# A change to a kernel

A Trainium2 kernel in raw Bass. Each change is traced through the code before it is run; then its result is given, and at the end why.

## The inputs

From the reference program:

~~~python
kernel_name = 'mk_conv_attn_hybrid_d4_conv_nchw512_r4_86b449'
~~~

The reference program's inputs, by name, type and shape:

~~~text
x: float32 [16, 128, 32, 32]
L0_conv_conv_w: float32 [128, 8, 3, 3]
L0_conv_bn1_gamma: float32 [128]
L0_conv_bn1_beta: float32 [128]
L0_conv_bn2_gamma: float32 [128]
L0_conv_bn2_beta: float32 [128]
L0_conv_prelu_a: float32 [128]
L1_conv_w_qkv: float32 [384, 128]
L1_conv_w_dw: float32 [384, 1, 5, 5]
L1_conv_w_pw: float32 [48, 8, 8]
L1_conv_w_proj: float32 [128, 256]
L1_conv_bn_gamma: float32 [128]
L1_conv_bn_beta: float32 [128]
L2_attn_wq_s: float32 [128, 128]
L2_attn_wk_s: float32 [128, 128]
L2_attn_wv_r: float32 [128, 32]
L2_attn_wq_r: float32 [128, 128]
L2_attn_wk_ret: float32 [16, 16]
L2_attn_w_out: float32 [128, 128]
L2_ffn_router_w: float32 [11, 128]
L2_ffn_W1: float32 [6, 128, 341]
L2_ffn_b1: float32 [6, 341]
L2_ffn_W2: float32 [6, 341, 128]
L2_ffn_b2: float32 [6, 128]
L3_attn_Wq: float32 [128, 4096]
L3_attn_bq: float32 [4096]
L3_attn_Wk: float32 [128, 1024]
L3_attn_bk: float32 [1024]
L3_attn_Wv: float32 [128, 1024]
L3_attn_bv: float32 [1024]
L3_attn_Wo: float32 [1024, 128]
L3_attn_bo: float32 [128]
L3_ffn_gate_w: float32 [1, 128, 8]
L3_ffn_experts: float32 [8, 128, 128]
~~~

## The kernel

This version passes the check below. Parts that the changes do not touch are left out, as marked.

~~~python
from contextlib import ExitStack
import concourse.bass as bass
from concourse import mybir
F32 = mybir.dt.float32
BF16 = mybir.dt.bfloat16
ALU = mybir.AluOpType
ACT = mybir.ActivationFunctionType
AX = mybir.AxisListType
C = 128
B = 16
HW = 32
N = HW * HW
T = B * N
CH = 512
NCH = T // CH
EPS = 1e-5
class Chain:
    def __init__(self, eng, sem, base=0):
        self.eng, self.sem, self.base, self.n = eng, sem, base, 0
# ... lines 20 to 33 left out
    def sb(self, name, shape, dt=F32):
        return self.ctx.enter_context(self.nc.sbuf_tensor(f"{self.tag}_{name}", shape, dt))
    def ps(self, name, shape, dt=F32):
        return self.ctx.enter_context(self.nc.psum_tensor(f"{self.tag}_{name}", shape, dt))
    def sem(self, name):
        self.sems.append(self.nc.alloc_semaphore(f"{self.tag}_{name}"))
        return self.sems[-1]
# ... lines 41 to 54 left out
        s = m.sem("step")
# ... lines 56 to 69 left out
def rsqrt_eps(g, step, K, out, var, eps):
    n = out.shape[-1]
    step(g.tensor_scalar(out, var, float(eps), None, ALU.add))
    step(g.tensor_tensor(out, out, K["neghalf"][:, 0:n], ALU.pow))
def phase_conv(nc, K, D, X):
# ... lines 75 to 78 left out
    with Mem(nc, "conv") as m:
        Y = m.sb("Y", [C, T])
        stats = K["stats"]
        mv = m.sb("mv", [C, B, 2])
        gmask = m.sb("gmask", [C, C])
        sm = m.sb("small", [C, 20, B])
# ... lines 85 to 103 left out
        mask_ready = m.sem("mask_ready")
        img_ready = m.sem("img_ready")
# ... lines 106 to 126 stand in the diff
                    g.dma_start(par[:, i:i + 1], col(D["L0_conv_" + name])).then_inc(par_in, 16)
                g.dma_start(wrow[:, :], D["conv_w"]).then_inc(par_in, 16)
# ... lines 129 to 138 left out
                rsqrt_eps(g, step, K, RG, VG, EPS)
# ... lines 140 to 147 left out
                rsqrt_eps(g, step, K, S2, V2, EPS)
                g.sem_inc(s2_ready, 1)
            @block.tensor
            def _(pe):
# ... lines 152 to 157 left out
                with pe.Fori(0, B // 2) as i:
                    for u in range(2):
                        pe.wait_ge(img_ready, 2 * i + u + 1)
                        for h in range(2):
                            pe.wait_ge(acc_saved, 4 * i + 2 * u + h - 1 + 2)
# ... lines 163 to 169 left out
            def _(v):
# ... lines 171 to 193 left out
                step(v.tensor_scalar(C0, C0, -1.0, None, ALU.mult))
# ... lines 195 to 198 left out
                step(v.tensor_mul(RV, RG, RG))
# ... lines 200 to 206 left out
                step(v.tensor_scalar(A1, RG, S1, None, ALU.mult))
                step(v.tensor_scalar(BB1, C0, M1, S1, ALU.subtract, ALU.mult))
                step(v.tensor_scalar(BB1, BB1, B1v, None, ALU.add))
# ... lines 210 to 224 left out
                step(v.tensor_reduce(SW, wrow[:, :], AX.X, ALU.add, apply_absolute_value=True))
# ... lines 226 to 228 left out
                with v.Fori(0, NCH // 2) as i:
                    for h in range(2):
                        v.wait_ge(acc_saved, 2 * i + h + 1 + 2)
                        v.bn_stats(stats[:, bass.ds(2 * i + h, 1), :],
                                   Y[:, bass.ds((2 * i + h) * CH, CH)]).then_inc(stat_done, 1)
                v.wait_ge(stat_done, NCH)
                step(v.bn_aggr(csum[:, :], stats[:, :, :]))
# ... lines 236 to 238 left out
                v.wait_ge(s2_ready, 1)
                step(v.tensor_mul(S2, S2, SW))
# ... lines 241 to 262 stand in the diff
                a.activation(wtap[:, :, :], wtap[:, :, :], ACT.Sign).then_inc(act, 1)
                a.wait_ge(coef1_ready, 1)
                a.wait_ge(border_ready, 2)
                a.sem_inc(acc_saved, 2)
                def signs(b, u):
                    a.activation(img[u][:, 1:HW + 1, 1:HW + 1],
                                 X[:, bass.ds(b * N, N)].rearrange("c (y x) -> c y x", x=HW), ACT.Sign,
                                 bias=sm[:, 9, bass.ds(b, 1)], scale=sm[:, 8, bass.ds(b, 1)]).then_inc(img_ready, 1)
                def save(b, h):
                    a.wait_ge(acc_ready, 2 * b + h + 1)
                    a.copy(Y[:, bass.ds(b * N + h * CH, CH)], acc[h][:, :]).then_inc(acc_saved, 1)
                signs(0, 0)
                signs(1, 1)
                with a.Fori(0, B // 2 - 1) as i:
                    for u in range(2):
                        save(2 * i + u, 0)
                        save(2 * i + u, 1)
                        signs(2 * i + u + 2, u)
# ... lines 281 to 307 stand in the diff
PATTERN = ((0, 0), (0, 1), (0, 2), (0, 3))
# ... lines 309 to 319 left out
def tap_weights(w_dw):
# ... lines 321 to 325 left out
    for g, (gy, gx) in enumerate(PLACES):
        for t, (py, px) in enumerate(PATTERN):
            y, x = gy + py, gx + px
            if 0 <= y < 5 and 0 <= x < 5 and (y, x) not in seen:
                seen.add((y, x))
                out[t, :, :, :, g] = w[:, :, :, y, x].transpose(2, 0, 1)
    for s, (y, x) in enumerate(SINGLES):
        seen.add((y, x))
# ... lines 334 to 336 left out
def wait_if(eng, sem, value):
    if not isinstance(value, int) or value > 0:
        eng.wait_ge(sem, value)
def over_batches(eng, batch):
    batch(0, 0, 0)
    batch(1, 1, 0)
    with eng.Fori(1, B // 2 - 1) as i:
        for u in range(2):
            batch(2 * i + u, u, 0)
    batch(B - 2, 0, 0)
    batch(B - 1, 1, 1)
# ... lines 348 to 350 left out
        23: [("vk", "base")]}
# ... lines 352 to 358 stand in the diff
    for g in range(TAP_SLOTS):
        yield g, [s for s in SLOT.get(g, ()) if not (last if "base" in s else first)]
def phase_linatt(nc, K, D, X):
    with Mem(nc, "la") as m:
# ... lines 363 to 368 left out
        dwq = m.sb("dwq", [C, N])
# ... lines 370 to 376 left out
        agg = m.sb("agg", [C, 2, N])
        q_base = [m.sb(f"qb{u}", [C, N]) for u in range(2)]
        q_agg = m.sb("qa", [C, N])
# ... lines 380 to 384 left out
        rec = m.sb("rec", [C, CH])
# ... lines 386 to 391 stand in the diff
        tp = [bank[:, :].rearrange("p (r c) -> p r c", c=C) for bank in rb]
        nb = [m.ps(f"nb{u}", [C, CH]) for u in range(2)]
# ... lines 394 to 399 stand in the diff
        rep_in = {p: m.sem(f"rep_in{p}") for p in (1, 2)}
# ... lines 401 to 407 left out
        y_out = [m.sem("y_out0"), m.sem("y_out1")]
# ... lines 409 to 416 left out
        def acc_project(b):
            return 12 * b - 6 if not isinstance(b, int) or b else 0
        def acc_aggregate(b, last):
            return 12 * b + (6 if last else 12)
        def tp_base(b):
            return 10 * b - 4 if not isinstance(b, int) or b else 0
        def tp_aggregate(b, last):
            return 10 * b + (6 if last else 12)
        def vk_base(b):
# ... lines 426 to 434 stand in the diff
                sp.dma_start(dwt[:, :, :, :], D["w_taps"]).then_inc(w_in, 16)
                sp.dma_start(taps[:, :], D["w_qtaps"]).then_inc(w_in, 16)
                def replicate(b, u):
                    for p in (1, 2):
                        sp.wait_ge(acc_saved, 12 * b + 2 * p if not isinstance(b, int) or b else 2 * p + 2)
                        for j in range(4):
# ... lines 441 to 447 stand in the diff
                g.memset(pad[0][:, :, :], 0.0).then_inc(pad_zero, 1)
# ... lines 449 to 461 left out
                g.sem_inc(const_ready, 1)
                with g.Fori(0, B) as b:
                    for h in range(2):
                        g.wait_ge(y_saved, 2 * b + h + 1)
                        g.dma_start(D["proj"][:, bass.ds(b * N + h * CH, CH)], y[h][:, :]).then_inc(y_out[h], 16)
                g.wait_ge(y_out[0], 16 * B)
                g.wait_ge(y_out[1], 16 * B)
# ... lines 469 to 478 stand in the diff
                        if c == 3 and isinstance(b, int) and b == 1:
                            pe.wait_ge(vk_saved, 1)
                        pe.matmul(acc[(c + 2) % 4][:, :], wqkv[:, p, :], X[:, bass.ds(b * N + h * CH, CH)],
# ... lines 482 to 485 left out
                def four_taps(b, n, c, g, last):
                    p, h = c // 2 + 1, c % 2
                    if g == 0 and c < 2:
                        if h == 0:
                            pe.wait_ge(rep_in[1], 256 * b + 256)
                        wait_if(pe, acc_saved, n if last else n + c - 3)
                    if g == NF - 1 and c == 1:
                        pe.wait_ge(rep_in[2], 256 * b + 256)
                        wait_if(pe, acc_saved, n)
                        if not isinstance(b, int) or b:
# ... lines 496 to 521 left out
                def queries(b, n, last):
                    pe.wait_ge(tap_done, TAPS * b + TAPS)
                    wait_if(pe, y_saved, 2 * b)
                    for h in range(2):
                        pe.wait_ge(acc_saved, n + 1 + h)
# ... lines 527 to 530 left out
                def work(step, b, u, last, n_acc):
                    kind = step[0]
                    base = "base" in step
                    if kind == "tp":
# ... lines 535 to 537 left out
                        if c == 0:
                            pe.wait_ge(acc_saved, (acc_project(b) if base else acc_aggregate(b, last)) + 6)
# ... lines 540 to 548 left out
                    elif kind == "vk":
                        tiles = 9 if base else 8
                        n = tp_base(b) if base else tp_aggregate(b, last)
                        pe.wait_ge(acc_saved, n_acc + 2 if base else n_acc)
# ... lines 553 to 557 left out
                    elif kind == "den":
                        pe.wait_ge(vk_saved, vk_aggregate(b, last) + 1)
                        pe.wait_ge(acc_saved, n_acc)
# ... lines 561 to 566 left out
                    elif kind == "nr":
                        h = step[1]
                        pe.wait_ge(rec_ready, b + 1)
                        if h == 0:
                            pe.wait_ge(tp_saved, tp_aggregate(b, True) + 4 if last or isinstance(b, int) and b == B - 2
# ... lines 572 to 585 left out
                    else:
                        h = step[1]
                        pe.wait_ge(o_ready, 4 * b + 2 * h + 2)
                        pe.wait_ge(acc_saved, n_acc + 1)
                        if h == 1:
                            pe.wait_ge(y_saved, 2 * b + 1)
                        pe.matmul(yp[:, :], wproj[:, 0, :], o[0][:, :], start=True, stop=False)
                        pe.matmul(yp[:, :], wproj[:, 1, :], o[1][:, :], start=False, stop=True).then_inc(y_mm, 1)
# ... lines 594 to 599 stand in the diff
                    n = acc_aggregate(b, last)
                    for i, steps in slot_work(isinstance(b, int) and b == 0, last):
                        taps_at(b, n, i, last)
                        for step in steps:
                            work(step, b + 1 if "base" in step else b - 1, 1 - u, False, n)
                    queries(b, n, last)
                over_batches(pe, batch)
                for step in OUTPUTS:
                    work(step, B - 1, 1, True, acc_aggregate(B - 1, True) + 4)
# ... lines 609 to 614 stand in the diff
                step(v.tensor_tensor(pwt[:, :, :, :].rearrange("p a j c -> p (a j) c"),
                                     pwt[:, :, :, :].rearrange("p a j c -> p (a j) c"),
# ... lines 617 to 622 left out
                v.sem_inc(wagg_ready, 1)
                step(v.memset(densel[:, :, :], 0.0))
# ... lines 625 to 630 stand in the diff
                    if kind == "vk":
                        w, s = (u, 0) if base else (2, 1)
# ... lines 633 to 639 left out
                    elif kind == "den":
                        v.wait_ge(den_ready, b + 1)
                        v.tensor_scalar(rec[:, :], dp[:, :], EPS_ATT, None, ALU.add).then_inc(den_read, 1)
# ... lines 643 to 651 left out
                def tap(b, u, t):
# ... lines 653 to 657 left out
                    else:
                        v.wait_ge(tap_done, TAPS * b + t)
                        v.scalar_tensor_tensor(out, image, taps[:, t:t + 1], out, ALU.mult, ALU.add).then_inc(tap_done, 1)
                def statistics(b):
                    for h in range(2):
                        v.wait_ge(y_saved, 2 * b + h + 1)
                        v.bn_stats(stats[:, bass.ds(2 * b + h, 1), :], y[h][:, :]).then_inc(y_stat, 1)
                for step in BASE_STEPS:
                    work(step, 0, 0, False)
                def batch(b, u, last):
                    first = isinstance(b, int) and b == 0
                    t = 0
                    for i, steps in slot_work(first, last):
                        for t in range(t, t + TAPS_AT.get(i, 0)):
                            tap(b, u, t)
# ... lines 673 to 678 stand in the diff
                for step in OUTPUTS:
                    work(step, B - 1, 1, True)
# ... lines 681 to 686 stand in the diff
                    for c in range(6):
                        p, h = divmod(c, 2)
                        if h == 0 and (not isinstance(b, int) or b >= 2):
# ... lines 690 to 695 left out
                        a.copy(interior(u, p, 16 * h, 16), acc[(c + 2) % 4][:, :].rearrange("c (y x) -> c y x", x=HW)).then_inc(acc_saved, 1)
                def chunk(b, c, last):
# ... lines 698 to 700 left out
                    if part == 2:
                        a.activation(q_agg[:, cols], acc[h][:, :], ACT.Relu).then_inc(acc_saved, 1)
                    else:
                        if h == 0:
                            wait_if(a, tp_ready, tp_aggregate(b - 1, False) + 2 * part + 2 if not isinstance(b, int) or b else 0)
                        a.copy(agg[:, part, cols], acc[c][:, :]).then_inc(acc_saved, 1)
                def work(step, b, last):
                    if step[0] == "tp":
# ... lines 709 to 714 left out
                        if p == 1:
                            a.activation(kT[:, lo:hi, :], tp[c % 2][:, 0:hi - lo, :], ACT.Relu).then_inc(tp_saved, 1)
# ... lines 717 to 724 left out
                    elif step[0] == "y":
# ... lines 726 to 728 left out
                        wait_if(a, y_out[h], 16 * b)
# ... lines 730 to 733 left out
                def batch(b, u, last):
                    if not last:
                        project(b + 1, 1 - u)
                    for i, steps in slot_work(isinstance(b, int) and b == 0, last):
                        for c in DRAIN_AT.get(i, ()):
# ... lines 739 to 744 stand in the diff
                for step in OUTPUTS:
                    work(step, B - 1, True)
def phase_linatt_norm(nc, K, D, X):
    with Mem(nc, "lan") as m:
        y = [m.sb(f"y{u}", [C, 2 * N]) for u in range(2)]
# ... lines 750 to 755 left out
        lin_ready, sum_ready = m.sem("lin_ready"), m.sem("sum_ready")
        pool, vec = m.sem("pool"), m.sem("vec")
        W = 2 * N
        NT = T // W
        with nc.Block() as block:
            @block.sync
            def _(sp):
                def load(k, u):
                    sp.dma_start(y[u][:, :], D["proj"][:, bass.ds(k * W, W)]).then_inc(y_in[u], 16)
                load(0, 0)
                load(1, 1)
                with sp.Fori(1, NT // 2) as i:
                    for u in range(2):
                        sp.wait_ge(sum_ready, 2 * i + u - 1)
# ... lines 770 to 779 left out
            def _(v):
                step = Chain(v, vec)
                step(v.bn_aggr(mv[:, :], K["stats"][:, :, :]))
# ... lines 783 to 789 left out
                with v.Fori(0, NT // 2) as i:
                    for u in range(2):
                        v.wait_ge(lin_ready, 2 * i + u + 1)
                        xb = X[:, bass.ds((2 * i + u) * W, W)]
                        v.tensor_add(xb, xb, y[u][:, :]).then_inc(sum_ready, 1)
            @block.scalar
            def _(a):
                a.wait_ge(coef_ready, 1)
                with a.Fori(0, NT // 2) as i:
                    for u in range(2):
                        a.wait_ge(y_in[u], 16 * i + 16)
                        a.activation(y[u][:, :], y[u][:, :], ACT.Identity, bias=T0, scale=S).then_inc(lin_ready, 1)
def over(eng, total, step, r=2, peel=1):
# ... lines 803 to 811 left out
class LayerNorm:
    def __init__(self, m, K, X, r=2):
        self.K, self.X, self.r = K, X, r
# ... lines 815 to 824 left out
    def sync(self, sp, n, u):
        wait_if(sp, self.front_ready, n - self.r + 1)
        sp.dma_start(self.xs[u][:, :], self.X[:, bass.ds(n * CH, CH)]).then_inc(self.staged[u], 16)
# ... lines 828 to 850 left out
    def gpsimd(self, g, n, u):
        g.wait_ge(self.mv_ready, n + 1)
        wait_if(g, self.xt_ready, n - self.r + 1)
        rstd, shift = self.ab[u][:, 0, :], self.ab[u][:, 1, :]
        g.tensor_tensor(rstd, self.mv[u][:, :, 1], self.K["eps"][:, :], ALU.add).then_inc(self.gp, 1)
# ... lines 856 to 858 left out
        g.tensor_tensor(shift, self.mv[u][:, :, 0], rstd, ALU.mult).then_inc(self.gp, 1)
        g.wait_ge(self.gp, 3 * n + 3)
        g.tensor_tensor(shift, shift, self.K["negone"][:, :], ALU.mult).then_inc(self.ab_ready, 1)
    def scalar(self, a, n, u, used=None):
# ... lines 863 to 866 left out
        for r in range(4):
            last = a.activation(self.xt[u][:, r, :], self.front[u][:, r, :], ACT.Identity,
                                bias=self.ab[u][:, 1, r:r + 1], scale=self.ab[u][:, 0, r:r + 1])
# ... lines 870 to 882 left out
def phase_attn_prep(nc, K, D, X):
    R = 4
    with Mem(nc, "ap") as m:
# ... lines 886 to 903 left out
        with nc.Block() as block:
            @block.sync
            def _(sp):
# ... lines 907 to 909 left out
                def store(k, w, last):
# ... lines 911 to 914 left out
                    sp.dma_start(D["u"][:, bass.ds(4 * k, 4), :], us[w][:, :, :]).then_inc(u_out[w], 16)
                over(sp, NCH, store, R)
                for w in range(R):
                    sp.wait_ge(z_out[w], 16 * NCH // R)
                    sp.wait_ge(u_out[w], 16 * NCH // R)
# ... lines 920 to 930 left out
                def step(n, w, last):
                    ln.gpsimd(g, n, w % 2)
                    if not isinstance(n, int) or n > 1:
                        lows(n - 2, (w - 2) % R)
# ... lines 935 to 943 left out
                def step(n, u, last):
                    ln.tensor_back(pe, n, u)
                    if ahead(n):
                        ln.tensor_front(pe, n + 2, u)
                    pe.wait_ge(ln.saved, n + 1)
                    for z, w in enumerate((wq, wk)):
                        wait_if(pe, left1, 2 * n - 1 + z)
                        pe.matmul(pz[z][:, :], w[:, :], xc[u][:, :], start=True, stop=True).then_inc(z_ready, 1)
                    for h in range(2):
                        wait_if(pe, uv_saved, 2 * n - 1 + h)
                        for r in range(2):
                            k = 2 * h + r
                            done = pe.matmul(puv[h][:, r, :], xc[u][:, k * C:(k + 1) * C], wuv[:, :], start=True, stop=True)
                        done.then_inc(uv_ready, 1)
# ... lines 958 to 969 left out
                def step(n, w, last):
                    u = w % 2
                    wait_if(v, uv_ready, 2 * n - 2)
                    ln.vector_save(v, n, xc[u][:, :])
                    if not isinstance(n, int) or n > 0:
                        results(n - 1, (w - 1) % R)
                    if ahead(n):
                        ln.vector_stats(v, n + 2, u)
# ... lines 978 to 992 left out
            def _(a):
                def step(n, w, last):
                    if not isinstance(n, int) or n > 0:
                        mids(n - 1, (w - 1) % R)
                    if not last:
                        ln.scalar(a, n + 1, (w + 1) % 2)
                    if ahead(n, 3):
                        ln.sync(a, n + 3, (w + 1) % 2)
                    for z in range(2):
                        a.wait_ge(z_ready, 2 * n + z + 1)
                        wait_if(a, z_out[w], 16 // R * (n - w))
                        a.activation(part[w][:, z, 0, :], pz[z][:, :], ACT.Copy, scale=SCALE if z == 0 else 1.0).then_inc(high, 1)
# ... lines 1005 to 1025 left out
SUM_AT = (30, 14)
# ... lines 1027 to 1050 left out
def phase_attn(nc, K, D, X):
# ... lines 1052 to 1056 left out
    with Mem(nc, "at") as m:
# ... lines 1058 to 1061 left out
        sums = m.sb("sums", [C, 4, CH])
# ... lines 1063 to 1078 left out
        w_in, const_ready = m.sem("w_in"), m.sem("const_ready")
# ... lines 1080 to 1097 left out
        def side_at(b, what, last=False):
# ... lines 1099 to 1121 left out
        with nc.Block() as block:
            @block.sync
            def _(sp):
# ... lines 1125 to 1136 left out
                def values_of(b, u):
                    sp.dma_start(rvt[u][:, :, :], D["u"][:, bass.ds(8 * b, 8), C:C + RVW]).then_inc(rv_in[u], 16)
                def search_of(b, h):
                    sp.dma_start(ub[h][:, :, :], D["u"][:, bass.ds(8 * b + 4 * h, 4), 0:C]).then_inc(u_in[h], 16)
# ... lines 1141 to 1170 left out
            def _(g):
                for u in range(2):
                    g.memset(ko[u][KQ:KM, :, :], 1.0).then_inc(const_ready, 1)
                def pair(b, i):
# ... lines 1175 to 1177 left out
                    g.tensor_tensor(pairs[i % 2][:, :, :], P[a][:, :, :], P[a + 1][:, :, :], ALU.add).then_inc(pair_done, 1)
                def retrieve(b, h, part, tokens):
# ... lines 1180 to 1199 left out
                    elif part == 3:
                        g.wait_ge(e_ready, 2 * b + h + 1)
                        g.tensor_tensor(sm1[:, :], sim[:, :, 0], sim[:, :, 1], ALU.add).then_inc(esum_ready, 1)
# ... lines 1203 to 1230 left out
            def _(pe):
                pe.wait_ge(w_in, 16)
                pe.wait_ge(const_ready, 2)
                def fill(w, b, u, free, bank):
                    wait_if(pe, side_saved, free)
                    kind = w[0]
                    if kind == "max":
                        s, rest = divmod(w[1], 16)
# ... lines 1239 to 1260 left out
                def score(b, u, k, i):
                    g, j = divmod(k, 8)
                    half, quad = divmod(g, 2)
# ... lines 1264 to 1319 left out
            def _(v):
                def drain(w, b, u, at, bank):
# ... lines 1322 to 1356 left out
                    else:
                        xb = X[:, bass.ds((b - 1) * N + w[1] * CH, CH)]
# ... lines 1359 to 1383 left out
            def _(a):
# ... lines 1385 to 1393 left out
                def save(b, g, what):
                    half, quad = divmod(g, 2)
# ... lines 1396 to 1429 left out
def phase_norm(nc, K, X, Y, tag, tokens=None):
# ... lines 1431 to 1443 left out
                def step(n, u, last):
                    if tokens is None:
                        ln.scalar(a, n, u)
                        return
                    wait_if(a, tok_out[u], 16 // R * (n - u))
                    ln.scalar(a, n, u)
                    a.wait_ge(ln.xt_ready, n + 1)
                    a.dma_start(tokens[bass.ds(n * CH, CH), :].rearrange("(r p) c -> p r c", p=C), ln.xt[u][:, :, :])\
                     .then_inc(tok_out[u], 16)
# ... lines 1453 to 1458 left out
                def step(n, u, last):
                    ln.tensor_back(pe, n, u)
                    if ahead(n, R):
                        ln.tensor_front(pe, n + R, u)
# ... lines 1463 to 1467 left out
                def step(n, u, last):
                    ln.vector_save(v, n, Y[:, bass.ds(n * CH, CH)])
                    if ahead(n, R):
                        ln.vector_stats(v, n + R, u)
# ... lines 1472 to 1477 left out
FT = 16
# ... lines 1479 to 1575 left out
def phase_ffn(nc, K, D, X, Y, wcol, b2w):
    R = 4
    LEAD = 2
    with Mem(nc, "ff") as m:
# ... lines 1580 to 1589 left out
        with nc.Block() as block:
# ... lines 1591 to 1596 left out
            def _(pe):
                pe.wait_ge(w_in, 48)
                def up(b, j):
                    wait_if(pe, h_ready, ITEMS * b + j - R + 1)
                    half, f = divmod(j, FT)
                    pe.matmul(ph[j % R][:, :], w1[:, f, :], Y[:, bass.ds(b * N + half * CH, CH)],
                              start=True, stop=True).then_inc(h_mm, 1)
                def batch(b, u, last):
                    pe.wait_ge(w2_ready, b + 1)
                    for j in range(ITEMS):
                        half, f = divmod(j, FT)
                        if j + LEAD < ITEMS:
                            up(b, j + LEAD)
                        elif not last:
                            up(b + 1, j + LEAD - ITEMS)
                        if f == 0:
                            wait_if(pe, x_ready, 2 * b + half - 1)
                        pe.wait_ge(h_ready, ITEMS * b + j + 1)
                        done = pe.matmul(po[half][:, :], w2s[u][:, f, :], hs[j % R][:, :],
                                         start=(f == 0), stop=(f == FT - 1)).then_inc(h_used, 1)
# ... lines 1617 to 1620 left out
            def _(a):
                a.wait_ge(w_in, 48)
                def batch(b, u, last):
                    for j in range(ITEMS):
                        a.wait_ge(h_mm, ITEMS * b + j + 1)
                        wait_if(a, h_used, ITEMS * b + j - R + 1)
                        a.activation(hs[j % R][:, :], ph[j % R][:, :], ACT.Gelu,
                                     bias=b1[:, j % FT:j % FT + 1]).then_inc(h_ready, 1)
                over_batches(a, batch)
            @block.vector
            def _(v):
                v.wait_ge(w_in, 48)
                def scale(b, u):
# ... lines 1634 to 1636 left out
                def batch(b, u, last):
                    for half in range(2):
                        v.wait_ge(h_used, ITEMS * b + FT * (half + 1))
                        xb = X[:, bass.ds(b * N + half * CH, CH)]
                        v.scalar_tensor_tensor(xb, po[half][:, :], b2w[:, bass.ds(b, 1)], xb, ALU.add, ALU.add)\
                         .then_inc(x_ready, 1)
                        if half == 0 and not last:
                            scale(b + 1, 1 - u)
# ... lines 1645 to 1648 left out
def phase_gqa(nc, K, D, X, Y):
    GH = G8 * H4
    TL = N // C
    with Mem(nc, "gq") as m:
# ... lines 1653 to 1670 left out
        bias = [m.sb(f"bias{u}", [C, 1]) for u in range(2)]
# ... lines 1672 to 1685 left out
        with nc.Block() as block:
            @block.sync
            def _(sp):
# ... lines 1689 to 1692 left out
                def step(b, u, last):
                    wait_if(sp, s_mm, b - 1)
                    sp.dma_start(ys[u][:, :], Y[:, bass.ds(b * N, N)]).then_inc(y_in[u], 16)
                over(sp, B, step)
            @block.tensor
            def _(pe):
# ... lines 1699 to 1723 left out
                def sums(b):
                    pe.wait_ge(w_ready, b + 1)
                    pe.matmul(pws[:, :, :], K["ones"][:, :], sc[:, :, :], start=True, stop=True).then_inc(ws_mm, 1)
# ... lines 1727 to 1729 left out
                def step(b, u, last):
                    if not isinstance(b, int) or b + 2 < B:
                        scores(b + 2, u)
                    pe.wait_ge(a_ready, b + 1)
                    for h in range(2):
                        wait_if(pe, x_ready, 2 * b - 1 + h)
                        pe.matmul(po[h][:, :], A[u][:, :], Y[:, bass.ds(b * N + h * CH, CH)], start=True, stop=True).then_inc(o_mm, 1)
                    if not last:
                        sums(b + 1)
                over(pe, B, step)
            @block.scalar
            def _(a):
                with a.Fori(0, B) as b:
                    a.wait_ge(sub_ready2, b + 1)
                    a.activation(sc[:, :, :], sc[:, :, :], ACT.Exp, scale=C ** -0.5).then_inc(e_ready, 1)
            @block.vector
            def _(v):
# ... lines 1747 to 1802 left out
                def step(b, u, last):
                    st = Chain(v, dstep, NW * b + FIRST)
                    if not last:
                        below_max(b + 1, st)
                    mixing(b, u, st)
                    if not last:
                        weights(b + 1, st)
                        assert st.n == NW
                    for h in range(2):
                        v.wait_ge(o_mm, 2 * b + h + 1)
                        xb = X[:, bass.ds(b * N + h * CH, CH)]
                        v.scalar_tensor_tensor(xb, po[h][:, :], bias[u][:, :], xb, ALU.add, ALU.add).then_inc(x_ready, 1)
# ... lines 1815 to 1820 left out
def phase_route(nc, K, D, Y, ids, places, ws):
    with Mem(nc, "sk") as m:
# ... lines 1823 to 1843 left out
        before = m.sb("before", [C, E8, NT])
# ... lines 1845 to 1857 left out
        g_in, const_ready, pool = m.sem("g_in"), m.sem("const_ready"), m.sem("pool")
# ... lines 1859 to 1873 left out
        with nc.Block() as block:
            @block.sync
            def _(sp):
                sp.wait_ge(const_ready, 1)
                for j in range(4):
                    sp.dma_start(gw[:, j, 32 * j:32 * j + E8], D["gate_w"]).then_inc(g_in, 16)
                sp.wait_ge(const_ready, 2)
# ... lines 1881 to 1885 left out
            def _(g):
                step = Chain(g, pool)
                step(g.memset(gw[:, :, :], 0.0))
                g.sem_inc(const_ready, 1)
# ... lines 1890 to 1897 left out
                g.sem_inc(const_ready, 1)
            @block.tensor
            def _(pe):
                pe.wait_ge(g_in, 64)
                pe.wait_ge(const_ready, 2)
                def step(n, u, last):
                    wait_if(pe, g_copied, n - 1)
                    for j in range(4):
                        done = pe.matmul(pp[u][:, :, :].rearrange("p t e -> p (t e)"), gw[:, j, :],
                                         Y[:, bass.ds((4 * n + j) * CH, CH)], start=(j == 0), stop=(j == 3))
                    done.then_inc(g_mm, 1)
                    if not isinstance(n, int) or n:
                        tokens(n - 1, 1 - u)
# ... lines 1911 to 1950 left out
                def step(n, u, last):
                    a.wait_ge(g_mm, n + 1)
                    wait_if(a, g_tp, n - 1)
                    a.copy(gT[u][:, :], pp[u][:, :, :].rearrange("p t e -> p (t e)")).then_inc(g_copied, 1)
# ... lines 1955 to 2056 left out
def phase_experts(nc, K, D, X, ids, places, ws):
    TI = N // C
    with Mem(nc, "ex") as m:
# ... lines 2060 to 2072 left out
        with nc.Block() as block:
            @block.gpsimd
            def _(g):
# ... lines 2076 to 2078 left out
                for e in range(E8):
# ... lines 2080 to 2082 left out
                    g.indirect_dma_start(D["res"], bass.IndirectOffsetOnAxis(ap=places[:, e:e + 1], axis=0), give[:, e, :], None,
                                         compute_op=ALU.add).then_inc(added, 16)
# ... lines 2085 to 2088 left out
                def step(b, u, last):
                    wait_if(sp, x_mm, 2 * b - 6)
                    sp.dma_start(rows[u][:, :, :], D["res"].rearrange("(p t) c -> p t c", p=C)[:, bass.ds(b * TI, TI), :])\
                      .then_inc(rows_in[u], 16)
# ... lines 2093 to 2104 left out
                def step(b, u, last):
                    pe.wait_ge(rows_in[u], 4 * (b - u) + 16)
                    for h in range(2):
                        wait_if(pe, x_ready, 2 * b + h - 3)
                        for r in range(4):
                            done = pe.transpose(px[u % 2][h][:, r, :], rows[u][:, 4 * h + r, :], K["ident"][:, :])
                        done.then_inc(x_mm, 1)
                over(pe, B, step, 4)
            @block.vector
            def _(v):
# ... lines 2115 to 2120 left out
                def step(b, u, last):
                    for h in range(2):
                        v.wait_ge(x_mm, 2 * b + h + 1)
                        xb = X[:, bass.ds(b * N + h * CH, CH)]
                        v.tensor_tensor(xb, xb, px[u][h][:, :, :].rearrange("p r c -> p (r c)"), ALU.add).then_inc(x_ready, 1)
                over(v, B, step)
            @block.scalar
            def _(a):
                def step(b, u, last):
                    a.wait_ge(x_ready, 2 * b + 2)
                    a.dma_start(D["out"][bass.ds(b, 1)].rearrange("o c n -> c (o n)"), X[:, bass.ds(b * N, N)]).then_inc(out[u], 16)
# ... lines 2132 to 2134 left out
def build(nc, D):
    with ExitStack() as ctx:
        def sb(name, shape, dt=F32):
            return ctx.enter_context(nc.sbuf_tensor(name, shape, dt))
# ... lines 2139 to 2146 stand in the diff
        D["res"] = nc.dram_tensor("res", [T, C], F32).ap()
        D["u"] = nc.dram_tensor("u", [C, T // C, C + RVW], F32).ap()
# ... lines 2149 to 2154 left out
        with Mem(nc, "ffn") as m:
            Y = m.sb("Y", [C, T])
            wcol, b2w = m.sb("wcol", [C, FT, B]), m.sb("b2w", [C, B])
            phase_norm(nc, K, X, Y, "n2")
            phase_router(nc, K, D, Y, wcol, b2w)
            phase_ffn(nc, K, D, X, Y, wcol, b2w)
        with Mem(nc, "gqa") as m:
            Y = m.sb("Y", [C, T])
            phase_norm(nc, K, X, Y, "n3")
            phase_gqa(nc, K, D, X, Y)
        with Mem(nc, "moe") as m:
            Y = m.sb("Y", [C, T])
            ids, places = (m.sb(x, [C, E8], mybir.dt.int32) for x in ("ids", "places"))
            ws = m.sb("ws", [C, E8])
            phase_norm(nc, K, X, Y, "n4", D["tokens"])
            phase_route(nc, K, D, Y, ids, places, ws)
            phase_experts(nc, K, D, X, ids, places, ws)
def layout(inputs):
# ... lines 2173 to 2175 left out
    out = {"x": x["x"].reshape(B, C, N),
# ... lines 2177 to 2190 left out
    out["wq_rT"] = x["L2_attn_wq_r"].T
    out["wk_retT"] = np.tile(x["L2_attn_wk_ret"].T, (8, 8))
# ... lines 2193 to 2216 left out
    arrays, D = {}, {}
    for name, a in data.items():
        arrays[f"in_{name}_dram"] = a
        D[name] = nc.dram_tensor(f"in_{name}_dram", a.shape, mybir.dt.from_np(a.dtype), kind="ExternalInput").ap()
# ... lines 2221 to 2224 left out
~~~

## The check

Each version is built for the chip and then run in the instruction-level simulator with its race detector on. The run must end, and the outputs must be finite and agree with the reference within bounds. A version can fail by a data race, a semaphore race, a deadlock, NaN or inf, wrong values, a read of memory that it has not written, or a refusal by the build. The simulator fills memory that was never written with NaN and refuses most reads of bytes that still belong to an earlier tile.

## Change 1, to the kernel above

~~~diff
--- before.py
+++ after.py
@@ -106,21 +106,23 @@
         acc_ready, stat_done, acc_saved = m.sem("acc_ready"), m.sem("stat_done"), m.sem("acc_saved")
         wsig_ready = m.sem("wsig_ready")
         border_ready = m.sem("border_ready")
-        coef2_ready = m.sem("coef2_ready")
-        lin_ready, sum_ready, negpart_ready = m.sem("lin_ready"), m.sem("sum_ready"), m.sem("negpart_ready")
-        res_ready = m.sem("res_ready")
-        negpart = [m.sb(f"negpart{u}", [C, N]) for u in range(2)]
+        y_out = m.sem("y_out")
         G1, B1v, G2, B2v, PA = (par[:, i:i + 1] for i in range(5))
         MEAN, VAR = mv[:, :, 0], mv[:, :, 1]
         MG, VG, DEV, T0, RG, RDEV, RV, C0, A1, BB1, T2, T1 = (sm[:, i, :] for i in range(12))
         M1, V1, S1, MC, VC, S2, SW, WM, WV, WR, V2, T2C, TC, ONEMA = (cv[:, i:i + 1] for i in range(14))
         csum = m.sb("csum", [C, 2])
+        resid = K["resid"]
         with nc.Block() as block:
             @block.sync
             def _(sp):
                 for q in range(4):
                     sp.dma_start(X[:, q * 4 * N:(q + 1) * 4 * N].rearrange("c (b n) -> c b n", n=N),
                                  D["x"][4 * q:4 * q + 4].rearrange("b c n -> c b n")).then_inc(x_in[q], 16)
+                with sp.Fori(0, B) as b:
+                    sp.wait_ge(acc_saved, 2 * b + 4)
+                    sp.dma_start(D["conv"][:, bass.ds(b * N, N)], Y[:, bass.ds(b * N, N)]).then_inc(y_out, 16)
+                sp.wait_ge(y_out, 16 * B)
             @block.gpsimd
             def _(g):
                 for i, name in enumerate(("bn1_gamma", "bn1_beta", "bn2_gamma", "bn2_beta", "prelu_a")):
@@ -241,22 +243,10 @@
                 step(v.tensor_mul(S2, S2, G2))
                 step(v.tensor_mul(TC, csum[:, 0:1], S2))
                 step(v.tensor_sub(T2C, B2v, TC))
-                step(v.tensor_scalar(ONEMA, PA, -1.0, 1.0, ALU.mult, ALU.add))
-                step(v.tensor_scalar(T2, C0, T2C, None, ALU.add))
-                v.sem_inc(coef2_ready, 1)
-                with v.Fori(0, B // 2) as i:
-                    for u in range(2):
-                        b = 2 * i + u
-                        xb, yb = X[:, bass.ds(b * N, N)], Y[:, bass.ds(b * N, N)]
-                        v.wait_ge(lin_ready, b + 1)
-                        v.scalar_tensor_tensor(yb, xb, sm[:, 4, bass.ds(b, 1)], yb, ALU.mult, ALU.add)\
-                         .then_inc(sum_ready, 1)
-                        v.wait_ge(sum_ready, 2 * b + 1)
-                        v.tensor_add(xb, xb, yb).then_inc(sum_ready, 1)
-                        v.wait_ge(sum_ready, 2 * b + 2)
-                        v.wait_ge(negpart_ready, b + 1)
-                        v.scalar_tensor_tensor(xb, negpart[u][:, :], ONEMA, xb, ALU.mult, ALU.add)\
-                         .then_inc(res_ready, 1)
+                step(v.tensor_scalar(resid[:, 2 * B:2 * B + 1], PA, -1.0, 1.0, ALU.mult, ALU.add))
+                step(v.tensor_copy(resid[:, 2 * B + 1:2 * B + 2], S2))
+                step(v.tensor_scalar(resid[:, B:2 * B], C0, T2C, None, ALU.add))
+                step(v.tensor_copy(resid[:, 0:B], RG))
             @block.scalar
             def _(a):
                 a.wait_ge(par_in, 7 * 16)
@@ -281,27 +271,6 @@
                 for b in (B - 2, B - 1):
                     save(b, 0)
                     save(b, 1)
-                a.wait_ge(coef2_ready, 1)
-                def affine(b):
-                    yb = Y[:, bass.ds(b * N, N)]
-                    a.activation(yb, yb, ACT.Identity, bias=sm[:, 10, bass.ds(b, 1)], scale=S2).then_inc(lin_ready, 1)
-                def negative_part(b, u):
-                    a.wait_ge(sum_ready, 2 * b + 1)
-                    a.activation(negpart[u][:, :], Y[:, bass.ds(b * N, N)], ACT.Relu, scale=-1.0)\
-                     .then_inc(negpart_ready, 1)
-                affine(0)
-                affine(1)
-                for b in (0, 1):
-                    negative_part(b, b)
-                    affine(b + 2)
-                with a.Fori(1, B // 2 - 1) as i:
-                    for u in range(2):
-                        a.wait_ge(res_ready, 2 * i + u - 1)
-                        negative_part(2 * i + u, u)
-                        affine(2 * i + u + 2)
-                for b in (B - 2, B - 1):
-                    a.wait_ge(res_ready, b - 1)
-                    negative_part(b, b % 2)
 HD = 8
 PARTS = 3
 SIDE = 36
@@ -352,7 +321,8 @@
 BASE_STEPS = [s for g in sorted(SLOT) for s in SLOT[g] if "base" in s]
 OUTPUTS = [s for g in sorted(SLOT) for s in SLOT[g] if "base" not in s]
 TAPS = 25
-TAPS_AT = {4: 12, 6: 1, 12: 5, 17: 6, 21: 1}
+TAPS_AT = {4: 12, 6: 1, 12: 5, 17: 4, 19: 2, 21: 1}
+RES_LINE, RES_SUM, RES_REST = 7, 18, 20
 DRAIN_AT = {FIRST_SINGLE + len(SINGLES) - 1: (0, 1), TAP_SLOTS - NF - 1: (2,), TAP_SLOTS - 1: (3,)}
 assert sum(TAPS_AT.values()) == TAPS
 def slot_work(first, last):
@@ -386,6 +356,9 @@
         recs = [m.sb(f"recs{u}", [C, CH]) for u in range(2)]
         o = [m.sb(f"o{u}", [C, CH]) for u in range(2)]
         y = [m.sb(f"y{u}", [C, CH]) for u in range(2)]
+        res = [m.sb(f"res{h}", [C, CH]) for h in range(2)]
+        resid = K["resid"]
+        shift = m.sb("shift", [C, 1])
         stats = K["stats"]
         acc = [m.ps(f"acc{u}", [C, CH]) for u in range(4)]
         rb = [m.ps(f"rb{u}", [C, CH]) for u in range(2)]
@@ -394,6 +367,9 @@
         vkp = {"agg": acc[3], "base": acc[1]}
         dp, yp = acc[2], acc[0]
         w_in = m.sem("w_in")
+        res_in = [m.sem(f"res_in{h}") for h in range(2)]
+        shift_ready, linear, summed, negative, x_final = (
+            m.sem(x) for x in ("shift_ready", "linear", "summed", "negative", "x_final"))
         pool, vec = m.sem("pool"), m.sem("vec")
         const_ready, pad_zero, wagg_ready = m.sem("const_ready"), m.sem("pad_zero"), m.sem("wagg_ready")
         acc_ready, acc_saved = m.sem("acc_ready"), m.sem("acc_saved")
@@ -426,9 +402,16 @@
             return 2 * b - 1 if not isinstance(b, int) or b else 0
         def vk_aggregate(b, last):
             return 2 * b + (1 if last else 2)
+        def unfinished(b):
+            return not isinstance(b, int) or b + 2 < B
         with nc.Block() as block:
             @block.sync
             def _(sp):
+                def residual(b):
+                    for h in range(2):
+                        wait_if(sp, x_final, 2 * b + h - 1)
+                        sp.dma_start(res[h][:, :], D["conv"][:, bass.ds(b * N + h * CH, CH)]).then_inc(res_in[h], 16)
+                residual(0)
                 sp.dma_start(wqkv[:, :, :], D["w_qkvT"]).then_inc(w_in, 16)
                 sp.dma_start(wproj[:, :, :], D["w_projT"]).then_inc(w_in, 16)
                 sp.dma_start(pwt[:, :, :, :], D["w_pwT"]).then_inc(w_in, 16)
@@ -441,7 +424,12 @@
                             for t in range(4):
                                 sp.dma_start(rep[32 * t:32 * t + 32, p - 1, j, :],
                                              pad[u][32 * j:32 * j + 32, p, SHIFTS[t]:SHIFTS[t] + REP]).then_inc(rep_in[p], 16)
-                over_batches(sp, lambda b, u, last: replicate(b, u))
+                def batch(b, u, last):
+                    replicate(b, u)
+                    if unfinished(b):
+                        residual(b + 2)
+                residual(1)
+                over_batches(sp, batch)
             @block.gpsimd
             def _(g):
                 step = Chain(g, pool)
@@ -469,10 +457,9 @@
             @block.tensor
             def _(pe):
                 pe.wait_ge(w_in, 80)
-                pe.wait_ge(wagg_ready, 1)
-                pe.wait_ge(const_ready, 1)
                 def project(b):
                     n = acc_project(b)
+                    pe.wait_ge(x_final, 2 * b + 2)
                     for c in range(6):
                         p, h = divmod(c, 2)
                         wait_if(pe, acc_saved, n + c - 3)
@@ -594,6 +581,8 @@
                 project(0)
                 for step in BASE_STEPS:
                     work(step, 0, 0, False, 4)
+                pe.wait_ge(wagg_ready, 1)
+                pe.wait_ge(const_ready, 1)
                 def batch(b, u, last):
                     if not last:
                         project(b + 1)
@@ -609,6 +598,26 @@
             @block.vector
             def _(v):
                 step = Chain(v, vec)
+                def half(b, h):
+                    return X[:, bass.ds(b * N + h * CH, CH)]
+                def sums(b):
+                    for h in range(2):
+                        v.wait_ge(linear, 2 * b + h + 1)
+                        v.scalar_tensor_tensor(res[h][:, :], half(b, h), resid[:, bass.ds(b, 1)], res[h][:, :], ALU.mult, ALU.add)\
+                         .then_inc(summed, 1)
+                    for h in range(2):
+                        v.wait_ge(summed, 4 * b + h + 1)
+                        v.tensor_tensor(half(b, h), half(b, h), res[h][:, :], ALU.add).then_inc(summed, 1)
+                def rest(b):
+                    for h in range(2):
+                        v.wait_ge(negative, 2 * b + h + 1)
+                        v.scalar_tensor_tensor(half(b, h), res[h][:, :], resid[:, 2 * B:2 * B + 1], half(b, h), ALU.mult, ALU.add)\
+                         .then_inc(x_final, 1)
+                    if not isinstance(b, int) or b + 1 < B:
+                        v.tensor_copy(shift[:, :], resid[:, bass.ds(B + b + 1, 1)]).then_inc(shift_ready, 1)
+                v.tensor_copy(shift[:, :], resid[:, B:B + 1]).then_inc(shift_ready, 1)
+                sums(0)
+                rest(0)
                 v.wait_ge(w_in, 80)
                 step(v.reduce_sum(mask32[:, :], K["mask8"][:, :].rearrange("p (t c) -> p c t", t=4), AX.X))
                 step(v.tensor_tensor(wpq[:, :], pwt[:, 0, :, :].rearrange("p j c -> p (j c)"), K["mask8"][:, :], ALU.mult))
@@ -625,6 +634,8 @@
                 for s in range(2):
                     step(v.tensor_copy(densel[:, s, 16 * s:16 * s + 16], K["mask8"][:, 0:C:HD]))
                 v.wait_ge(const_ready, 1)
+                sums(1)
+                rest(1)
                 def work(step, b, u, last):
                     kind = step[0]
                     base = "base" in step
@@ -673,6 +684,10 @@
                         t += i in TAPS_AT
                         for step in steps:
                             work(step, b + 1 if "base" in step else b - 1, 1 - u, False)
+                        if i == RES_SUM and unfinished(b):
+                            sums(b + 2)
+                        if i == RES_REST and unfinished(b):
+                            rest(b + 2)
                     if not first:
                         statistics(b - 1)
                 over_batches(v, batch)
@@ -681,6 +696,19 @@
                 statistics(B - 1)
             @block.scalar
             def _(a):
+                def lines(b):
+                    a.wait_ge(shift_ready, b + 1)
+                    for h in range(2):
+                        a.wait_ge(res_in[h], 16 * b + 16)
+                        a.activation(res[h][:, :], res[h][:, :], ACT.Identity, bias=shift[:, :],
+                                     scale=resid[:, 2 * B + 1:2 * B + 2]).then_inc(linear, 1)
+                def negatives(b):
+                    for h in range(2):
+                        a.wait_ge(summed, 4 * b + h + 3)
+                        a.activation(res[h][:, :], res[h][:, :], ACT.Relu, scale=-1.0).then_inc(negative, 1)
+                for b in range(2):
+                    lines(b)
+                    negatives(b)
                 a.wait_ge(pad_zero, 2)
                 def project(b, u):
                     n = acc_project(b)
@@ -739,6 +767,10 @@
                             chunk(b, c, last)
                         for step in steps:
                             work(step, b + 1 if "base" in step else b - 1, False)
+                        if i == RES_LINE and unfinished(b):
+                            lines(b + 2)
+                        if i == RES_REST and unfinished(b):
+                            negatives(b + 2)
                     for c in (4, 5):
                         chunk(b, c, last)
                 over_batches(a, batch)
@@ -2139,8 +2171,9 @@
         K = {"ident": sb("ident", [C, C]), "ones": sb("ones", [C, C]),
              "neghalf": sb("neghalf", [C, C]), "mask8": sb("mask8", [C, C]),
              "eps": sb("eps", [C, 4]), "negone": sb("negone", [C, 4]),
-             "stats": sb("bnstats", [C, NCH, 6])}
+             "stats": sb("bnstats", [C, NCH, 6]), "resid": sb("resid", [C, 2 * B + 2])}
         X = sb("X", [C, T])
+        D["conv"] = nc.dram_tensor("conv", [C, T], F32).ap()
         D["proj"] = nc.dram_tensor("proj", [C, T], F32).ap()
         D["qk"] = nc.dram_tensor("qk", [2, 3, C, T], BF16).ap()
         D["tokens"] = nc.dram_tensor("tokens", [T, C], F32).ap()
~~~

### Trace

1. The hunks, in order.
 - Conv semaphores: coef2/lin/sum/negpart/res and both `negpart` tiles go; `y_out` and `resid` arrive.
 - Conv sync: a loop stores Y to DRAM `conv`.
 - Conv vector: the residual loop goes; four steps fill `resid`.
 - Conv scalar: affine and negative_part go.
 - Slot constants: `TAPS_AT` splits 6 into 4+2; `RES_LINE, RES_SUM, RES_REST = 7, 18, 20`.
 - Linatt allocation: `res[2]`, `shift`, two `res_in`, five semaphores.
 - Linatt sync: `residual(b)`.
 - PE: the `wagg_ready` and `const_ready` waits move below `BASE_STEPS`; `project` waits on `x_final`.
 - Vector: `sums`, `rest`. Scalar: `lines`, `negatives`.
 - build: `resid` [C,34], DRAM `conv`.

2. Conv store. `a.sem_inc(acc_saved, 2)` runs first and each `save` adds 1, so after both halves of b the value is 2+2(b+1) = 2b+4. The loop waits for 2b+4: 4 at b=0, 34 at b=15. Each store follows its copies. `y_out` is waited only at 16*B = 256, the full total of 16 DMAs, so the Trainium skill's warning on partial counts of a shared DMA semaphore does not bite. The stats reads of Y are reads beside a read.

3. Is the algebra kept? Old: yb = S2·Y + (C0+T2C), yb += X·RG, X += yb, X += ONEMA·relu(−yb). New: `resid[0:B]`=RG, `[B:2B]`=C0+T2C, `[2B]`=1−PA, `[2B+1]`=S2. `lines` uses bias `shift` (column B+b) and scale column 2B+1; `sums` multiplies X by column b and then adds; `negatives` is Relu with scale −1; `rest` uses column 2B. The formula is identical. All 34 columns are written: 0..15, 16..31, 32, 33.

4. Does `res[h]` get reused too early? `residual(b)` waits x_final 2b+h−1. `rest(b-1)` half h brings the count to 2(b−1)+h+1 = 2b+h−1, which is its last reader. For b=0 the values −1 and 0 are skipped. `lines` waits res_in[h] 16b+16, with one DMA per half per b and the next issued only after x_final. That ordering closes it.

5. Counts on `summed`: 4 per batch. `sums` adds 2 in the first loop; the second loop waits 4b+h+1, covering the write of `res[h]`. `negatives` waits 4b+h+3, so the add that reads `res[h]` has finished before Relu overwrites it. `rest` waits negative 2b+h+1, which also carries the X add. Vector read-after-writes are thus semaphore covered, as the Trainium skill demands, since the DRAIN is no fence.

6. `shift`: the initial copy gives 1, and `rest(b)` gives b+2 after both `negative` counts. ACT runs `lines` before `negatives` in a strict FIFO, so the readers of `shift` are done before the overwrite. `lines(b)` waits b+1. For symbolic b' up to 15 in `rest`, the extra copy reads column 16+16 = 32, inside the 34 and written.

7. Which batches are covered? 0 and 1 are done up front. Batches 0 and 1 do 2 and 3; Fori i=1..6 gives b=2..13 and therefore 4..15; 14 and 15 are refused by `unfinished`. Sixteen in all, on sync, ACT and Vector alike.

8. Startup deadlock? ACT `lines(0)` needs shift 1 and res_in 16; Vector `sums(0)`, `rest(0)` come before its w_in wait. Sync issues residual(0), the weights, then residual(1) waiting x_final 1 and 2. Vector reaches `sums(1)` after `const_ready`, fed by gpsimd. PE `project(0)` needs x_final 2. The chain advances.

9. Steady deadlock? Middle trip b=5: PE batch 5 projects 6 and needs x_final 14, from `rest(6)` in Vector batch 4 at slot 20. That needs `negatives(6)` in ACT batch 4 at slot 20, `sums(6)` at slot 18, `lines(6)` in ACT batch 4 at slot 7, and residual(6). Sync issues residual(6) after replicate(4), whose waits are acc_saved 50 and 52: chunks of batch 3, whose saves begin at acc_aggregate(3)=48. Its own x_final waits, 11 and 12, come from `rest(5)` in batch 3. Everything points backwards. Within slot 20 both engines run their steps before the residual part, and ACT's wait there is for Vector slot 18. No cycle appears.

10. b=0 on the same path: replicate(0) waits acc_saved 4 and 6, met by project(0). residual(2) waits x_final 3 and 4, met by `rest(1)` before Vector's work begins. PE project(1) at c=3 needs vk_saved 1, from Vector's base work after `rest(1)`; PE issued that base matmul earlier. Consistent.

11. Taps: 12+1+5+4+2+1 = 25. `t += i in TAPS_AT` steps on after slots 17 and 19 too, so t goes 18..21, 22..23, 24. `queries` waits for all 25, so the split moves nothing it relies on.

12. Moved PE waits. `wagg_ready` covers the aggregated weights, which `four_taps` uses, after the new place. What in the base steps might come from gpsimd under `const_ready`? Base tp reads the padded tile (ACT waits pad_zero 2 before saving into it) and presumably `K["ident"]`; base vk reads transposed tiles that ACT writes. The gpsimd constants between pad_zero and `const_ready` are left out. If one were a column read by the vk matmul, PE's wait for x_final 2 would not order it: x_final 2 comes from `rest(0)`, before Vector's own `const_ready` wait. The printed lines do not show such a column, so this stays open as a possible race.

13. X against PE: `project(b)` waits x_final 2b+2, and `rest` is the last writer of X for b. Vector writes b+2 while PE reads other batches. The new operands all lie in SBUF, fp32, on 128 partitions, and [C,1] scalars are legal on Vector and ScalarE. The new linatt space is about 4 KiB plus 4 bytes, and `resid` takes 136; no total can be formed.

14. Weighing. Counts, reuse and algebra close. The riskiest new access is `project` reading X as Vector finishes it, closed by `pe.wait_ge(x_final, 2 * b + 2)`. The residual doubt is the `const_ready` move over hidden lines, which would show as a race. The forecast is a pass.

Verdict before the run: it passes the check (chance of passing: 70 in 100).

### Result

The version passed the check. It also gave the right result on a Trainium2 chip.

## Why change 1 passed

A near version deadlocked:

~~~text
DeadlockException: Deadlock detected!
simulate(): machine quiescent with 59 timeline(s) still parked — deadlock:
  core 0 I-1217: parked on SemWait { wait: SyncWait { sync_type: semaphore, id: 119, ant_name: Some("la_tp_saved"), wait_mode: sem_ge_imm, wait_value: Some(12), wait_reg: None }, receive_overhead_ns: 29 }
  core 0 I-25321: parked on SemWait { wait: SyncWait { sync_type: semaphore, id: 131, ant_name: Some("la_y_saved"), wait_mode: sem_ge_reg, wait_value: None, wait_reg: Some("Pool_tmp_947") }, receive_overhead_ns: 8 }
[cut]
~~~

From that version to this one:

~~~diff
--- before.py
+++ after.py
@@ -323,5 +323,5 @@
 TAPS = 25
 TAPS_AT = {4: 12, 6: 1, 12: 5, 17: 4, 19: 2, 21: 1}
-LINEAR_AT, SUM_AT, REST_AT = 7, 18, 20
+RES_LINE, RES_SUM, RES_REST = 7, 18, 20
 DRAIN_AT = {FIRST_SINGLE + len(SINGLES) - 1: (0, 1), TAP_SLOTS - NF - 1: (2,), TAP_SLOTS - 1: (3,)}
 assert sum(TAPS_AT.values()) == TAPS
@@ -685,7 +685,7 @@
                         for step in steps:
                             work(step, b + 1 if "base" in step else b - 1, 1 - u, False)
-                        if i == SUM_AT and unfinished(b):
+                        if i == RES_SUM and unfinished(b):
                             sums(b + 2)
-                        if i == REST_AT and unfinished(b):
+                        if i == RES_REST and unfinished(b):
                             rest(b + 2)
                     if not first:
@@ -768,7 +768,7 @@
                         for step in steps:
                             work(step, b + 1 if "base" in step else b - 1, False)
-                        if i == LINEAR_AT and unfinished(b):
+                        if i == RES_LINE and unfinished(b):
                             lines(b + 2)
-                        if i == REST_AT and unfinished(b):
+                        if i == RES_REST and unfinished(b):
                             negatives(b + 2)
                     for c in (4, 5):
~~~

The slot name that triggers `sums` is the fragile point. `sums(b + 2)` runs only when `i == RES_SUM`, and `RES_SUM` is 18. The module also holds `SUM_AT = (30, 14)` further down. Python reads a global when the function runs, so in the near version `SUM_AT` was that tuple by then: `i == SUM_AT` compared an integer slot with a tuple and was never true. `sums(2)` was never emitted.

The two up-front batches leave `summed` at 8. At slot 20 of batch 0, ACT's `negatives(2)` waits for 4·2+0+3 = 11, and Vector's `rest(2)` waits `negative` 5 behind it. Both park for good. The message fits: the `la_tp_saved` wait for 12 is likely PE waiting for transposed tiles that ACT no longer saves, and the `la_y_saved` wait, through a Pool register, is the output store downstream. The stuck ACT and Vector waits themselves are cut from the message.

`RES_SUM` has no second binding in the printed lines, so `sums(2)` to `sums(15)` are emitted and every count is met. The rule is Python's name lookup, seen in the code; the link to the message is inferred. `LINEAR_AT` and `REST_AT` show no printed clash.

The trace in hindsight. The forecast was right. Recounted: `summed` 4 per batch, `x_final` 11 and 12 before `residual(6)`, `acc_saved` 50 and 52 in `replicate(4)`, 25 taps, `resid` 34 columns. Steps 7 and 9 decided it, as they show every residual batch emitted and each wait pointing backwards. Neither checked that the new module constants keep their value until the phase function runs, with `SUM_AT = (30, 14)` printed further down; that was the near version's fault, and this version does not have it. Step 12 rested on left-out gpsimd lines; the run settles its `const_ready` doubt, since no race was reported. Step 10's and step 8's startup order is borne out as well.

To carry over. When a change adds module-level constants that functions read later, search the whole file for another binding of the same name, because the last one wins and a comparison can silently go false. Then check that every emission guarded by such a constant really occurs, or the waits on its semaphore hang.
